# A change to a kernel

A Trainium2 kernel in raw Bass. Each change is traced through the code before it is run; then its result is given, and at the end why.

## The inputs

From the reference program:

~~~python
kernel_name = 'mk_xattn_ffn_d1_seqx_r2_1772a6'
~~~

The reference program's inputs, by name, type and shape:

~~~text
x: float32 [4, 2048, 512]
ctx_1024: float32 [4, 154, 512]
L0_xattn_Wq: float32 [1024, 512]
L0_xattn_Wk: float32 [512, 512]
L0_xattn_Wv: float32 [256, 512]
L0_xattn_Wo: float32 [512, 512]
L0_xattn_lam: float32 []
L0_xattn_g: float32 [512]
L0_ffn_ln1_g: float32 [512]
L0_ffn_ln1_b: float32 [512]
L0_ffn_w1: float32 [2048, 512]
L0_ffn_b1: float32 [2048]
L0_ffn_ln2_g: float32 [2048]
L0_ffn_ln2_b: float32 [2048]
L0_ffn_w2: float32 [512, 2048]
L0_ffn_b2: float32 [512]
~~~

## The kernel

This version passes the check below. Parts that the changes do not touch are left out, as marked.

~~~python
import math
from contextlib import ExitStack
import concourse.bass as bass
from concourse import mybir
F32 = mybir.dt.float32
F16 = mybir.dt.float16
ALU = mybir.AluOpType
ACT = mybir.ActivationFunctionType
AX = mybir.AxisListType
P = 128
D = 512
KD = D // P
BATCH, T, S = 4, 2048, 154
H, KV, DH = 16, 8, 32
HID = 2048
JH = HID // P
TB = 512
TT = TB // P
NBLK = BATCH * T // TB
BLK_PER_BATCH = T // TB
UNITS = 2 * H
KUNITS = 2 * KV
QM = UNITS * DH // P
UPT = P // DH
SR = S - P
# ... lines 26 to 42 left out
QATT, QEARLY = 4, 7
# ... lines 44 to 46 left out
X_HI_AT = {6: (0,), 7: (1,), 8: (2,), 9: (3,)}
X_LO_AT = {7: (0,), 8: (1,), 9: (2,), 10: (3,)}
# ... lines 49 to 62 stand in the diff
SUMS_BY_ACT, SUMS_BY_DVE = {17: 0, 19: 2, 20: 4, 22: 5, JH * 2: 7}, {18: 1, 20: 3, JH * 2: 6, JH * 2 + 1: 8}
VECTORS_AT = (1, 2, 3, 5, 6)
# ... lines 65 to 74 left out
def wait(eng, sem, c, per, k):
    if isinstance(c, int) and c * per + k <= 0:
        return
    eng.wait_ge(sem, c * per + k)
# ... lines 79 to 83 left out
def build(nc, x, ctx, wq, wk, wv, wo, lam, g, ln1_g, ln1_b, w1, b1, ln2_g, ln2_b, w2, b2, out):
    x_blk = x.rearrange("b t d -> (b t) d").rearrange("(c s p) d -> c p s d", s=TT, p=P)
# ... lines 86 to 88 left out
    VM = KV * DH
    with ExitStack() as es:
        def sb(name, shape, dt):
            return es.enter_context(nc.sbuf_tensor(name, shape, dt))
        def sem(name):
            return es.enter_context(nc.semaphore(name))
        ps = es.enter_context(nc.psum_tensor("ps", [P, 8, 512], F32))
        B_SREST, B_Q, B_O, B_L = 4, 5, 6, 7
        def row_bank(c, tb):
            return B_O + tb % 2
        def ffn_bank(tt):
            return 2 + tt if tt < 2 else B_Q
        def value_banks(gi):
            return (B_SREST, TT - 1) if gi == QM - 1 else (B_O, B_L)
# ... lines 103 to 114 stand in the diff
        vec_src = [(b1, JH), (ln2_g, JH), (ln2_b, JH), (g, KD), (ln1_g, KD), (ln1_b, KD)]
        NV = sum(n for _, n in vec_src)
        vec_cols = sb("vec_cols", [P, NV], F32)
# ... lines 118 to 122 left out
        wscale, wstep = sb("wscale", [P, 2], F32), sb("wstep", [P, 2], F32)
        b1ln16 = sb("b1ln16", [P, KD, 2], F16)
        g2_row, out_const = sb("g2_row", [P, D], F32), sb("out_const", [P, D], F32)
# ... lines 126 to 145 left out
        x_in = probs_raw[:, 0:TT * D].rearrange("p (s d) -> p s d", s=TT)
# ... lines 147 to 149 left out
        def x_split(tt):
            at = 4 * TB + tt * D if tt < 2 else 8 * TB + (tt - 2) * D
            return probs_raw[:, at:at + D].bitcast(F16).rearrange("p (e d) -> p e d", e=2)
# ... lines 153 to 159 stand in the diff
        p16 = sb("p16", [P, 2, 2, TB], F16)
        p16_raw = p16[:].rearrange("p a b t -> p (a b t)").bitcast(F32)
        ln2_rows, pick = p16_raw[0:4, 2 * P:2 * P + D], p16_raw[0:4, 0:2 * P].rearrange("p (e n) -> p e n", e=2)
        rows16 = sb("rows16", [P, 2, KD, TB], F16)
        x_in0 = rows16[:].rearrange("p e k t -> p (e k t)").bitcast(F32).rearrange("p (s d) -> p s d", s=TT)
# ... lines 165 to 167 left out
        attn_raw = sb("attn_raw", [P, 9 * TB], F32)
# ... lines 169 to 171 left out
        xhat = attn_raw[:, 0:TT * D].rearrange("p (s d) -> p s d", s=TT)
        gelu_t = attn_raw[:, 0:NG * TB].rearrange("p (b t) -> p b t", b=NG)
        gsq_t = attn_raw[:, NG * TB:2 * NG * TB].rearrange("p (b t) -> p b t", b=NG)
# ... lines 175 to 181 stand in the diff
        v_new = [attn_raw[:, at:at + 3 * TB // 2] for at in (6 * TB, 15 * TB // 2, 0, 3 * TB // 2)]
        v_first, v_second = attn_raw[:, 6 * TB:], attn_raw[:, 0:3 * TB]
        bias_sums = attn_raw[:, 8 * TB:8 * TB + 4 * JH].rearrange("p (e j) -> p e j", e=2)
        krows = k_att[0:2]
        ln2_16 = sb("ln2_16", [P, 2, 2, JH], F16)
        stats = sb("stats", [P, 2, TT, 6], F32)
# ... lines 188 to 196 left out
        s_ident0, s_ident, s_consts = sem("ident_zero"), sem("ident_ready"), sem("consts_ready")
        s_vec, s_vect, s_vecc = sem("vectors_loaded"), sem("vectors_transposed"), sem("vectors_copied")
        s_w = [sem(f"ffn_weights_loaded{n}") for n in range(W_PIECES)]
        s_stage = [sem(f"stage_loaded{n}") for n in range(NSTG)]
        s_tile, s_tile_hi, s_tile_out = sem("tile_transposed"), sem("tile_hi"), sem("tile_out")
        s_gcol = sem("g_scaled")
        s_kv, s_k_hi, s_k_lo = sem("kv_product"), sem("k_hi"), sem("k_lo")
        s_kst, s_vst = sem("k_stored"), [sem("v_stored0"), sem("v_stored1")]
        s_krst, s_vnew = sem("key_rows_stored"), sem("v_new")
# ... lines 206 to 212 stand in the diff
            "x_in_loaded", "x_res_loaded", "k_att_loaded", "v_att_loaded"))
        s_st1, s_ag1, s_var1, s_rstd1, s_xhat1 = (sem(n) for n in (
            "ln1_stats", "ln1_aggr", "ln1_var", "ln1_rstd", "ln1_rows"))
        s_off1 = sem("ln1_offsets")
        s_xt, s_xt_hi, s_xt_lo = sem("x_transposed"), sem("x_hi"), sem("x_lo")
        s_xr_hi, s_xr32, s_xr_lo, s_xd = sem("x_rows_hi"), sem("x_rows_f32"), sem("x_rows_lo"), sem("x_rows_transposed")
        s_q, s_q_hi, s_q_lo = sem("q_product"), sem("q_hi"), sem("q_lo")
        s_pair_seen = sem("q_pair_seen")
        s_qst = [sem("even_pair_stacked"), sem("odd_pair_stacked")]
        s_t, s_tmax, s_nmhi, s_nmlo, s_nmt, s_nmc, s_nmst = (sem(n) for n in (
            "row_scores", "row_max", "negmax_hi", "negmax_lo", "negmax_transposed", "negmax_copied", "negmax_stacked"))
        s_s, s_p, s_r_hi, s_r_lo, s_pv, s_ol1, s_o2, s_ol2, s_inv, s_att = (sem(n) for n in (
            "scores", "probs", "rest_probs_hi", "rest_probs_lo", "values_done", "first_copied", "second_values_read", "second_read", "inverse_sum", "attn_ready"))
        s_q32, s_y, s_out, s_diff = sem("q_copied"), sem("ffn_out_read"), sem("out_ready"), sem("attn_unscaled")
        s_att_hi, s_att_lo, s_sq, s_sqsum = sem("attn_hi"), sem("attn_lo"), sem("attn_square"), sem("attn_square_sum")
# ... lines 228 to 230 left out
        s_ht, s_ht_hi, s_ht_lo = sem("h_transposed"), sem("h_hi"), sem("h_lo")
        s_f1, s_gelu, s_gsq, s_gg_hi, s_gg_lo, s_acc = (sem(n) for n in (
            "hidden", "gelu", "gelu_square", "gelu_hi", "gelu_lo", "gelu_summed"))
        s_f2, s_sums, s_gln, s_rstd4, s_const = (sem(n) for n in (
            "ffn_out", "gelu_sums", "gelu_ln_step", "gelu_rstd", "const_added"))
        s_stored = [sem(f"out_stored{tt}") for tt in range(TT)]
        s_gstep, s_gscaled = sem("gelu_ln_small_step"), sem("gelu_ln_scaled")
# ... lines 238 to 242 left out
        N_KV_TILES = 2 * BATCH + D // P + VM // P
        KGRP = [(m, pair) for m in range(KUNITS * DH // P) for pair in range(BATCH // 2)]
        NTERN = 2 * JH
# ... lines 246 to 264 stand in the diff
            if r1 <= 14:
                return x_res_raw[:, (r0 - 10) * D:(r1 - 10) * D]
            return p16_raw[:, (r0 - 14) * D:(r1 - 14) * D]
        def weight_piece(g):
            n1 = len(W1_CUTS) - 1
            if g < n1:
                r0, r1 = W1_CUTS[g], W1_CUTS[g + 1]
                dst = w1_region(r0, r1)
                return dst, dst.rearrange("p (r d) -> p r d", d=D), w1.rearrange("(r p) d -> p r d", p=P)[:, r0:r1, :], (0, g)
            r = g - n1
            dst = gg_raw[:, r * HID:(r + 1) * HID]
# ... lines 276 to 286 stand in the diff
            def store_keys(m):
                sp.wait_ge(s_k_lo, 2 * m + 2)
                for c3, e in enumerate((0, 0, 1)):
                    dst = k_store[DH * c3:DH * c3 + DH, UPT * m:UPT * m + UPT, :, :]
                    sp.dma_start(dst.rearrange("d u b s -> u d (b s)"), k16[:, m, e, :, :].rearrange(
                        "p b s -> p (b s)")).then_inc(s_kst, 16)
            def setup():
                for n, (src, rows, _, _) in enumerate(tiles):
                    if n >= NSTG:
                        sp.wait_ge(s_tile, n - NSTG + 1)
                    sp.dma_start(stage[0:rows, n % NSTG, :], src).then_inc(s_stage[n % NSTG], 16)
                    if n == VEC_AT:
                        for at, (src, n_rows) in zip(vec_at, vec_src):
                            sp.dma_start(vec_rows[at:at + n_rows, :], src.rearrange("(k p) -> k p", p=P)).then_inc(s_vec, 16)
                        sp.dma_start(neglam[:], lam.rearrange("(a b) -> a b", a=1).broadcast_to([P, 1])).then_inc(s_vec, 16)
# ... lines 302 to 304 left out
                    for piece in LOADS_AT.get(n, ()):
                        _, dst, src, _ = weight_piece(piece)
# ... lines 307 to 323 left out
            def load_keys(b):
                if b:
                    wait(sp, s_s, b * BLK_PER_BATCH, 2 * QM, 0)
                sp.dma_start(k_att[0:STKM], k_store[:, :, b, :]).then_inc(s_katt, 16)
            def load_values(b):
                if b:
                    wait(sp, s_pv, b * BLK_PER_BATCH, QM, 0)
                sp.dma_start(v_att[:], v_store[b]).then_inc(s_vatt, 16)
            def load_x_in(c):
                if c <= 2:
                    wait(sp, s_xt, c, TT, 0)
                else:
# ... lines 336 to 342 stand in the diff
                sp.dma_start(x_res[:, tt, :], x_blk[c][:, tt, :]).then_inc(s_xres, 16)
            def stack_queries(c, p, before):
                wait(sp, s_q_lo, c, QM, 2 * p + 2)
                if before is not None:
                    sp.sem_inc(s_pair_seen, 1)
                    wait(sp, s_s, before, 2 * QM, 4 * p + 4)
                for i in range(UPT):
                    slots = stack[:, PAIR * p:PAIR * (p + 1), :].rearrange("p (n i) t -> p n i t", n=2)
                    for c3, e in enumerate((0, 1, 0)):
                        sp.dma_start(slots[DH * c3:DH * c3 + DH, :, i, :],
                                     q_pair[p % 2][DH * i:DH * i + DH, :, e, :]).then_inc(s_qst[p % 2], 16)
            def transpose_rows(c):
                wait(sp, s_q, c - 1, QM, QM)
# ... lines 356 to 359 left out
            def stack_maxima(c):
                wait(sp, s_nmc, c, 1, 1)
# ... lines 362 to 364 left out
            def store(c, tt):
                wait(sp, s_out, c, TT, tt + 1)
                sp.dma_start(out_blk[c][:, tt, :], x_res[:, tt, :]).then_inc(s_stored[tt], 16)
            def iteration(i):
                if i:
                    store(i - 1, 0)
                    for tt in range(1, TT):
                        store(i - 1, tt)
# ... lines 373 to 383 stand in the diff
                    load_x_in(i + 2)
                if i + 1 < NBLK and (i + 1) % BLK_PER_BATCH == 0:
                    load_values((i + 1) // BLK_PER_BATCH)
                if i + 1 < NBLK:
                    for p in range(0 if i else QATT // 2, QM // 2):
                        stack_queries(i + 1, p, i)
                    if i + 2 < NBLK:
                        transpose_rows(i + 2)
# ... lines 392 to 401 stand in the diff
            for tt in range(TT):
                store(NBLK - 1, tt)
            for tt in range(TT):
                sp.wait_ge(s_stored[tt], NBLK * 16)
        @block.gpsimd
        def _(pool):
            def setup():
                pool.memset(ident[:], 0.0).then_inc(s_ident0, 1)
# ... lines 410 to 414 left out
            def power(slot, ready, done, c):
                wait(pool, ready, c, 1, 1)
                pool.tensor_tensor(rstd[:, slot, :], var[:, slot, :], neghalf[:], ALU.pow).then_inc(done, 1)
            def power_half(c, n):
                cols = slice(n * TT // 2, (n + 1) * TT // 2)
                wait(pool, s_var3, c, 2, n + 1)
                pool.tensor_tensor(rstd[:, 2, cols], var[:, 2, cols], neghalf[:, cols], ALU.pow).then_inc(s_rstd3, 1)
            def q_lo(c, n):
                wait(pool, s_q_hi, c, QM, n + 1)
                pair = q_pair[n // 2 % 2]
# ... lines 425 to 436 left out
            def add_constant(c, tts):
# ... lines 438 to 440 left out
                for tt in tts:
                    pool.tensor_tensor(x_res[:, tt, :], x_res[:, tt, :], out_const[:], ALU.add).then_inc(s_const, 1)
            def sum_gelu(c, j):
# ... lines 444 to 449 left out
                else:
                    wait(pool, s_acc, c, JH - 1, j - 1)
                    for e, src in ((0, gelu_t), (1, gsq_t)):
                        ins = pool.tensor_tensor(acc[:, e, :], acc[:, e, :], src[:, j % NG, :], ALU.add)
                ins.then_inc(s_acc, 1)
# ... lines 455 to 461 stand in the diff
                        sum_squares(i, n)
                    elif what == "q" and ahead:
# ... lines 464 to 477 left out
                        sum_gelu(i, j)
# ... lines 479 to 487 stand in the diff
            add_constant(NBLK - 1, range(TT))
            power(3, s_gln, s_rstd4, NBLK - 1)
        @block.scalar
        def _(act):
            def setup():
                act.wait_ge(s_consts, 1)
                for n, (_, rows, kind, at) in enumerate(tiles):
                    act.wait_ge(s_tile, n + 1)
                    bank = ps[:, n % 4, :].rearrange("p (k r) -> p k r", k=KD)
                    if kind == "ctx":
                        b, r = at
                        act.copy(ctxT[:, :, b, r:r + rows], bank[:, :, 0:rows]).then_inc(s_tile_hi, 1)
# ... lines 500 to 510 left out
                    for g in keys_beside(n):
                        m, pair = KGRP[g]
# ... lines 513 to 515 left out
                        src = ps[:, 4 + g % 2, 0:2 * S].rearrange("p (b s) -> p b s", b=2)
# ... lines 517 to 519 left out
            def weight_sum(n):
# ... lines 521 to 528 left out
                if n not in range(len(tiles)):
                    act.wait_ge(s_kst, 16 * 3 * KUNITS // UPT)
                    abs_out = attn_raw[:, 4 * TB:6 * TB].bitcast(F16)
                act.activation(abs_out, src, ACT.Abs, accum_out=wabs[:, w, col:col + 1]).then_inc(s_aabs, 1)
            def x_hi(c, tts=range(TT)):
# ... lines 534 to 540 stand in the diff
                if n >= 2:
# ... lines 542 to 544 left out
                act.mul(q32[:, n % 2, :], ps[:, query_bank(c, n), :], 1.0 / WSCALE).then_inc(s_q32, 1)
                wait(act, s_q32, c, QM, n + 1)
                act.copy(q_pair[p % 2][:, n % 2, 0, :], q32[:, n % 2, :]).then_inc(s_q_hi, 1)
            def copy_first(c, gi):
                if gi % 2:
                    return
                wait(act, s_pv, c, QM, gi + 1)
                wait(act, s_ol2, c, KD, gi // 2)
                if gi == 0:
                    wait(act, s_sums, c, 1, 0)
                act.copy(o_first, ps[:, B_O, :])
                act.copy(l_first, ps[:, B_L, :]).then_inc(s_ol1, 1)
# ... lines 557 to 563 stand in the diff
                act.activation(probs[:, buf, 0:2, :], ps[:, 0:2, :], ACT.Exp).then_inc(s_p, 1)
                wait(act, s_s, c, 2 * QM, 2 * gi + 2)
                act.activation(probs[:, buf, 2:5, :], ps[:, 2:5, :], ACT.Exp).then_inc(s_p, 1)
                wait(act, s_p, c, 2 * QM, 2 * gi + 2)
# ... lines 568 to 573 stand in the diff
                elif mp >= 2:
                    wait(act, s_sqsum, c, KD - 1, mp - 1)
                act.activation(attn_sq[:, mp % 2, :], attn[:, mp % 2, :], ACT.Square,
# ... lines 577 to 582 left out
            def gelu(c, j):
# ... lines 584 to 589 left out
                act.activation(gelu_t[:, j % NG, :], ps[:, B_H + j % 2, :], ACT.Gelu, bias=bias1[:, j:j + 1],
                               scale=wstep[:, 0:1]).then_inc(s_gelu, 1)
                wait(act, s_gelu, c, JH, j + 1)
# ... lines 593 to 599 stand in the diff
            def ln1_rows(c, tts):
                wait(act, s_off1, c - 2, 1, 1)
                for tt in tts:
                    act.activation(x_in[:, tt, :], x_in[:, tt, :], ACT.Identity, bias=offset1[:, tt:tt + 1],
                                   scale=rstd[:, 0, tt:tt + 1]).then_inc(s_xr32, 1)
            def x_rows_hi(c, tts):
                for tt in tts:
                    wait(act, s_xr32, c - 2, TT, tt + 1)
                    act.copy(x_split(tt)[:, 0, :], x_in[:, tt, :]).then_inc(s_xr_hi, 1)
            def load_table(function):
                act.activation(table[:, 1:2], table[:, 0:1], function)
            def iteration(i):
                ahead, ahead2 = i < NBLK - 1, i < NBLK - 2
                for what, n in ATTEND if i else FIRST:
# ... lines 614 to 616 left out
                        copy_first(i, n)
# ... lines 618 to 624 stand in the diff
                if ahead:
                    for n in range(QATT, QEARLY):
# ... lines 627 to 651 left out
        def _(dve):
            def vector_columns():
# ... lines 654 to 658 left out
                dve.tensor_scalar(neglam[:], neglam[:], -1.0, None, ALU.mult).then_inc(s_gcol, 1)
            def setup():
                dve.memset(ones[:], 1.0)
                dve.memset(ones_rest[:], 0.0)
# ... lines 663 to 668 stand in the diff
                for i in range(UPT):
# ... lines 670 to 676 stand in the diff
                    if n == N_KV_TILES - 1:
                        vector_columns()
                    if kind == "wq":
                        dve.wait_ge(s_tile_hi, n + 1)
                        cols = slice(at * P, (at + 1) * P)
                        dve.scalar_tensor_tensor(wqT_lo[:, :, cols], bank, WSCALE, wqT_hi[:, :, cols],
                                                 ALU.mult, ALU.subtract).then_inc(s_tile_out, 1)
                    elif kind == "wo":
                        dve.wait_ge(s_tile_hi, n + 1)
                        cols = slice(at * P, (at + 1) * P)
# ... lines 687 to 690 left out
                    for g in keys_beside(n):
                        m, pair = KGRP[g]
                        dve.wait_ge(s_k_hi, g + 1)
                        src = ps[:, 4 + g % 2, 0:2 * S].rearrange("p (b s) -> p b s", b=2)
# ... lines 695 to 702 left out
                    for b in values_beside(n):
# ... lines 704 to 708 left out
                        bank = ps[:, 6 + b % 2, :]
                        dve.tensor_scalar(v_new[b][:, 0:VM], bank[:, 0:VM], OSCALE, None, ALU.mult).then_inc(s_vnew, 1)
                        for e in range(2):
                            if e:
                                dve.wait_ge(s_vnew, 9 * b + 5)
                            for i in range(UPT):
                                rows = slice(DH * i, DH * i + SR)
                                src = bank[rows, VM:2 * VM].rearrange("p (m e d) -> p m e d", e=2, d=DH)[:, :, i // 2, :]
# ... lines 717 to 727 left out
            def weight_scales():
# ... lines 729 to 735 left out
                dve.tensor_tensor(b1ln16[:, :, 1], b1ln_col, b1ln16[:, :, 0], ALU.subtract).then_inc(s_b1ln, 1)
# ... lines 737 to 741 left out
                dve.tensor_reduce(wtotal[:], ps[:, 4, 0:2 * (len(W1_CUTS) - 1)].rearrange("p (w c) -> p w c", w=2), AX.X,
                                  ALU.add).then_inc(s_scale, 1)
                dve.wait_ge(s_scale, 1)
                dve.tensor_scalar(wmean[:], wtotal[:], 1.0 / (HID * D), EPS, ALU.mult, ALU.max).then_inc(s_scale, 1)
                dve.wait_ge(s_scale, 2)
                dve.reciprocal(wscale[:], wmean[:]).then_inc(s_scale, 1)
                dve.wait_ge(s_scale, 3)
                dve.reciprocal(wstep[:], wscale[:]).then_inc(s_scale, 1)
# ... lines 750 to 768 stand in the diff
                dve.wait_ge(s_bias, 3)
                dve.scalar_tensor_tensor(bias1, bias_sums[:, 1, 0:JH], wstep[:, 0:1], bias1, ALU.mult,
                                         ALU.add).then_inc(s_bias, 1)
            def output_vectors(j):
                if j == VECTORS_AT[0]:
# ... lines 774 to 777 left out
                    dve.tensor_scalar(pick[:, 1, :], pick[:, 0, :], -1.0, 1.0, ALU.mult, ALU.add).then_inc(s_pick, 1)
# ... lines 779 to 781 left out
                elif j == VECTORS_AT[4]:
                    dve.wait_ge(s_spread, 1)
                    dve.tensor_copy(g2_row[:], ps[:, 0, :]).then_inc(s_rows, 1)
                    dve.scalar_tensor_tensor(out_const[:], ps[:, 1, :], wstep[:, 1:2], out_const[:], ALU.mult,
                                             ALU.add).then_inc(s_rows, 1)
# ... lines 787 to 793 stand in the diff
                wait(dve, s_st1, c, 1, 1)
                dve.memset(gate[:], 0.0)
                for tt in range(TT):
                    ins = dve.bn_aggr(mv[:, 0, tt, :], stats[:, 0, tt, :])
                ins.then_inc(s_ag1, 1)
                wait(dve, s_ag1, c, 1, 1)
                dve.tensor_scalar(var[:, 0, :], mv[:, 0, :, 1], EPS, None, ALU.add).then_inc(s_var1, 1)
            def ln1_offsets(c):
                wait(dve, s_rstd1, c, 1, 1)
                dve.scalar_tensor_tensor(offset1[:], mv[:, 0, :, 0], -1.0, rstd[:, 0, :], ALU.mult,
                                         ALU.mult).then_inc(s_off1, 1)
# ... lines 805 to 818 stand in the diff
                    wait(dve, s_xr_hi, c - 2, TT, tt + 1)
                    dve.tensor_tensor(x_split(tt)[:, 1, :], x_in[:, tt, :], x_split(tt)[:, 0, :],
# ... lines 821 to 844 left out
            def normalise(c, gi):
                mp = gi // 2
# ... lines 847 to 926 left out
            def add_ffn(c, tt, bank):
# ... lines 928 to 931 left out
                dve.scalar_tensor_tensor(x_res[:, tt, :], ps[:, bank, :], scale_g[:, tt:tt + 1], x_res[:, tt, :],
                                         ALU.mult, ALU.add).then_inc(s_y, 1)
            def add_shift(c, tt):
# ... lines 935 to 938 left out
                dve.scalar_tensor_tensor(x_res[:, tt, :], g2_row[:], shift_g[:, tt:tt + 1], x_res[:, tt, :],
                                         ALU.mult, ALU.add).then_inc(s_out, 1)
# ... lines 941 to 947 stand in the diff
                        rest_lo(i, n)
                    elif what == "v":
# ... lines 950 to 957 stand in the diff
                        add_ffn(i - 1, n, ffn_bank(n))
# ... lines 959 to 982 left out
            for what, n in DVE_PROLOGUE:
                if what == "t":
# ... lines 985 to 1002 stand in the diff
            for i in range(NBLK):
# ... lines 1004 to 1009 left out
        def _(pe):
            def setup():
                pe.wait_ge(s_ident, 2)
                for n, (_, rows, kind, at) in enumerate(tiles):
# ... lines 1014 to 1026 left out
                    for g in keys_beside(n):
                        m, pair = KGRP[g]
# ... lines 1029 to 1036 left out
                    for b in values_beside(n):
# ... lines 1038 to 1042 left out
                        bank = ps[:, 6 + b % 2, :]
# ... lines 1044 to 1055 left out
            def weight_totals():
                pe.wait_ge(s_abs, len(SUMS_BY_DVE))
                pe.wait_ge(s_aabs, len(SUMS_BY_ACT))
                pe.matmul(ps[:, 4, 0:2 * (len(W1_CUTS) - 1)], ones[:], wabs[:].rearrange("p w c -> p (w c)"), start=True,
# ... lines 1060 to 1076 stand in the diff
                wait(pe, s_q32, 0, QM, QM)
# ... lines 1078 to 1089 stand in the diff
                        ins = pe.matmul(ps[0:4, 1, :], ln2_16[:, :, :, n].rearrange("p e h -> p (e h)"), w2T[:, n, :],
                                        start=(n == 0), stop=(n == JH - 1))
# ... lines 1092 to 1098 left out
            def split_product(dst, w_hi, w_lo, r_hi, r_lo, first, last):
                pe.matmul(dst, w_hi, r_hi, start=first, stop=False)
                pe.matmul(dst, w_hi, r_lo, start=False, stop=False)
# ... lines 1102 to 1112 stand in the diff
                wait_rows(pe, s_xt_lo, s_xd, c)
                if c == 0:
                    if n >= 2:
                        wait(pe, s_q32, c, QM, n - 1)
# ... lines 1117 to 1122 stand in the diff
                    wait(pe, s_ol1, c - 1, KD, KD)
                elif 5 <= n < 7:
                    wait(pe, s_mid, c - 1, TT, n - 4)
                elif n == 7:
                    wait(pe, s_q32, c, QM, 6)
                for k in range(KD):
                    cols = slice(m * P, (m + 1) * P)
# ... lines 1130 to 1146 left out
            def transpose_maxima(c):
                wait(pe, s_nmlo, c, 1, 1)
                for tt in range(TT):
                    ins = pe.transpose(ps[:, B_O, 0:TB // 2].bitcast(F16)[:, tt * P:(tt + 1) * P],
                                       negmax16[:, tt, :, :].rearrange("p e u -> p (e u)"), ident16[:])
                ins.then_inc(s_nmt, 1)
            def scores(c, gi):
                if gi == 0:
                    wait(pe, s_nmst, c, 32, 32)
# ... lines 1156 to 1162 stand in the diff
                for i in range(UPT):
                    u = UPT * gi + i
# ... lines 1165 to 1172 left out
            def values(c, gi):
                m, buf = ORDER[gi] % (QM // 2), gi % 2
                b_o, b_l = value_banks(gi)
# ... lines 1176 to 1181 stand in the diff
                    wait(pe, s_o2, c, KD, gi // 2)
                for i in range(UPT):
                    kv = (UPT * m + i) // (H // KV)
                    pe.matmul(ps[DH * i:DH * i + DH, b_o, :], v_att[:, kv * DH:(kv + 1) * DH], probs[:, buf, i, :],
# ... lines 1186 to 1192 stand in the diff
                wait(pe, s_r_lo, c, QM, gi + 1)
                v_hi, v_lo = (v_att[:, VM:].bitcast(F16).rearrange("p (h n) -> p h n", h=2)[:, h, m * P:(m + 1) * P]
# ... lines 1195 to 1204 left out
            def out_projection(c, tt, pairs):
                wait(pe, s_att_lo, c, KD, pairs[-1] + 1)
                cols = slice(tt * P, (tt + 1) * P)
                for k in pairs:
                    ins = split_product(ps[:, tt, :], attn16[:, 0, k, cols], attn16[:, 1, k, cols], woT_hi[:, k, :],
                                        woT_lo[:, k, :], k == 0, k == KD - 1)
                if pairs[-1] == KD - 1:
# ... lines 1212 to 1218 stand in the diff
                    wait(pe, s_y, c - 1, TT, TT)
                for tt in range(TT):
# ... lines 1221 to 1253 left out
            def gelu_sums(c):
# ... lines 1255 to 1258 left out
                        ins = pe.matmul(ps[:, B_H, e * TT + tt:e * TT + tt + 1], acc[:, e, tt * P:(tt + 1) * P],
                                        ones[:, 0:1], start=True, stop=True)
# ... lines 1261 to 1275 stand in the diff
                        ffn_late(i - 1, n, range(JH // 4))
# ... lines 1277 to 1282 left out
                        ffn_late(i - 1, n, range(JH // 2, JH))
# ... lines 1284 to 1293 stand in the diff
                    out_projection(i, tt, (0, 1, 2))
# ... lines 1295 to 1321 left out
            for what, n in PE_PROLOGUE:
# ... lines 1323 to 1330 stand in the diff
                elif what == "a":
# ... lines 1332 to 1361 left out
~~~

## The check

Each version is built for the chip and then run in the instruction-level simulator with its race detector on. The run must end, and the outputs must be finite and agree with the reference within bounds. A version can fail by a data race, a semaphore race, a deadlock, NaN or inf, wrong values, a read of memory that it has not written, or a refusal by the build. The simulator fills memory that was never written with NaN and refuses most reads of bytes that still belong to an earlier tile. The race detector takes semaphore waits and drains, with what follows from them, as order. Queue order serves between TensorE's matmuls and transposes, except in the row-tile case below; on another engine it does not order a compute instruction's write after an earlier compute instruction's read, whatever the distance. It also counts as data races, when nothing orders them, two engines on one PSUM bank and 32-partition quadrant, reads included; two matmuls from different row tiles of one tiling mode into one bank and quadrant; and two Pool instructions in which different Q7 cores both read or both write the same 16 partitions, the cores being counted from each operand's start partition. A wait on an engine's compute instruction covers its earlier compute instructions. Most reads of SBUF or PSUM bytes last written under another tensor's name are refused, padding included.

## Change 1, to the kernel above

~~~diff
--- before.py
+++ after.py
@@ -49,14 +49,15 @@
 def tokens(text):
     return [(w[0], int(w[1:])) for w in text.split()]
 PE_PROLOGUE = tokens("x0 q0 q1 a0 q2 t0 t1 t2 q3 t3 t4 t5 q4 t6 t7 m0 q5 t8 t9 m1 q6 t10 m2 t11 q7 m3 t12 m4 t13 m5 t14 "
-                     "m6 t15 m7 m8 m9 m10 b0 x1 n0")
-DVE_PROLOGUE = tokens("x0 a0 t0 t1 t2 t3 t4 t5 t6 t7 t8 m0 t9 t10 m1 t11 m2 t12 m3 t13 m4 t14 s1 m5 t15 r1 m6 m7 m8 m9 m10 "
-                      "n0 b0 x1 n1")
-ACT_PROLOGUE = tokens("x0 q0 q1 a0 q2 t0 t1 t2 q3 t3 t4 t5 q4 t6 t7 q5 t8 t9 q6 t10 t11 q7 t12 t13 t14 t15 x1")
-POOL_PROLOGUE = tokens("q0 q1 q2 q3 q4 q5 q6 s1 q7")
-FIRST = tokens("q0 w0 s0 w1 s1 w2 v0 w3 s2 w4 v1 w5 s3 w6 v2 w7 s4 w8 a0 v3 w9 s5 w10 v4 q1 s6 a1 v5 q2 s7 q3 w11 v6 w12 a2 w13 "
-               "v7 w14 a3 w15")
-SIGNS_AHEAD = 3
+                     "m6 t15 m7 m8 m9 m10 n0")
+DVE_PROLOGUE = tokens("x0 a0 t0 t1 t2 t3 t4 t5 t6 t7 t8 m0 t9 t10 t11 m1 t12 t13 m2 t14 t15 m3 m4 m5 m6 m7 m8 m9 m10 n0 n1")
+ACT_PROLOGUE = tokens("x0 q0 q1 a0 q2 t0 t1 t2 q3 t3 t4 t5 q4 t6 t7 q5 t8 t9 q6 t10 t11 q7 t12 t13 t14 t15")
+POOL_PROLOGUE = tokens("q0 q1 q2 q3 q4 q5 q6 q7")
+FIRST = tokens("w0 s0 b0 r1 w1 x1 s1 w2 v0 w3 q0 s2 w4 v1 w5 s3 w6 v2 q1 w7 s4 a0 v3 w8 s5 q2 v4 s6 a1 v5 q3 s7 v6 a2 v7 a3 "
+               "w9 w10 w11 w12 w13 w14 w15")
+ROUNDED_AHEAD, SIGNS_AHEAD = 3, 2
+ROUNDER = 1.5 * 2.0 ** 23
+W1_ORDER = (6,) + tuple(n for n in range(16) if n != 6)
 W1_CUTS, W2_PIECES = (0, 4, 8, 10, 14, 16), 4
 W_PIECES = len(W1_CUTS) - 1 + W2_PIECES
 LOADS_AT = {14: (0,), 15: (1,), 16: (2, 3), 17: (4, 5), 18: (6,), 19: (7,), 20: (8,)}
@@ -103,12 +104,15 @@
         def query_bank(c, n):
             if c == 0:
                 return TT - 1 if n % 2 else B_Q
+            if c == 1 and n == 0:
+                return B_Q
             return (B_L, B_Q, B_Q, B_Q, B_L, 0, 1, 0)[n]
         B_H = 4
         wqT_hi, wqT_lo = sb("wqT_hi", [P, KD, 2 * H * DH], F16), sb("wqT_lo", [P, KD, 2 * H * DH], F16)
         woT_hi, woT_lo = sb("woT_hi", [P, KD, D], F16), sb("woT_lo", [P, KD, D], F16)
         w1T, w2T = sb("w1T", [P, KD, HID], F16), sb("w2T", [P, JH, D], F16)
-        ident, ident16, nident16 = sb("ident", [P, P], F32), sb("ident16", [P, P], F16), sb("nident16", [P, P], F16)
+        ident, ident16 = sb("ident", [P, P], F32), sb("ident16", [P, P], F16)
+        rounder = sb("rounder", [P, 1], F32)
         ones, ones_rest = sb("ones", [P, P], F32), sb("ones_rest", [P, P], F16)
         neghalf = sb("neghalf", [P, TT], F32)
         neglam = sb("neglam", [P, 1], F32)
@@ -153,7 +157,6 @@
         xrows16 = part(KD * TB).bitcast(F16).rearrange("p (e k t) -> p e k t", e=2, k=KD)
         x_res_raw = part(TT * D)
         x_res = x_res_raw.rearrange("p (s d) -> p s d", s=TT)
-        signs_late = x_res_raw.bitcast(F16).rearrange("p (n e t) -> p n e t", n=4, e=2)
         gg_raw = part(JH * TB)
         gg16 = gg_raw.bitcast(F16).rearrange("p (j e t) -> p j e t", j=JH, e=2)
         q32 = sb("q32", [P, 2, TB], F32)
@@ -175,7 +178,8 @@
         acc = attn_raw[:, 2 * NG * TB:(2 * NG + 2) * TB].rearrange("p (e t) -> p e t", e=2)
         sq_acc = sb("sq_acc", [P, TB], F32)
         negmaxT = sq_acc[0:2 * UNITS, 0:TB // 2].bitcast(F16)
-        signs = attn_raw[:, 0:8 * TB].bitcast(F16).rearrange("p (n e t) -> p n e t", n=8, e=2)
+        signs = attn_raw[:, 0:8 * TB].bitcast(F16).rearrange("p (n t) -> p n t", n=16)
+        sign_first = g2_row[:, 0:D // 2].bitcast(F16)
         k16 = attn_raw[:, 0:KV * BATCH * SPAD // 2].bitcast(F16).rearrange(
             "p (m e b s) -> p m e b s", m=KUNITS // UPT, e=2, b=BATCH)
         vec_rows = sq_acc[0:NV, 0:P]
@@ -206,7 +210,9 @@
         s_krows, s_v0 = sem("key_rows"), sem("v_cleared")
         s_aabs = sem("abs_summed_by_scalar")
         s_abs, s_abssum, s_scale = sem("abs_summed"), sem("abs_total"), sem("scale_step")
-        s_sign, s_ternT, s_ternC = sem("sign_ready"), sem("ternary_transposed"), sem("ternary_copied")
+        s_round, s_sign, s_ternT, s_ternC = (sem(n) for n in (
+            "weights_rounded", "sign_ready", "ternary_transposed", "ternary_copied"))
+        s_w2 = sem("w2_transposed")
         s_b1ln, s_l2, s_pick, s_lnrow, s_lncopy, s_spread, s_bias, s_rows = (sem(n) for n in (
             "b1ln_split", "ln2_split", "pick_ready", "ln2_product", "ln2_copied", "ln2_spread", "bias_ready", "rows_ready"))
         s_xin, s_xres, s_katt, s_vatt = (sem(n) for n in (
@@ -246,19 +252,21 @@
         NVEC = len(vec_src) + 2
         T_KEYS, T_VALUES = 2 * BATCH + D // P, N_KV_TILES + 2
         TERN_BANK = (0, 1, 2, 4)
+        def x_bank(c, tt):
+            return (B_Q, B_O, B_L, B_Q)[tt] if c else tt
         VEC_AT = N_KV_TILES - 3
         def keys_beside(n):
             return [g for g in range(len(KGRP)) if T_KEYS + g // 2 == n]
         def values_beside(n):
             return [b for b in range(BATCH) if T_VALUES + b == n]
         def ternary_bank(n):
-            return TERN_BANK[n % 4] if n < JH else B_Q
+            return TERN_BANK[n % 4]
         def ternary_out(n):
-            src = ps[:, ternary_bank(n), :].rearrange("p (k r) -> p k r", k=KD)
             if n < JH:
-                return w1T[:, :, n * P:(n + 1) * P], src
+                r = W1_ORDER[n]
+                return w1T[:, :, r * P:(r + 1) * P], ps[:, ternary_bank(n), :].rearrange("p (k r) -> p k r", k=KD)
             q, r = divmod(n - JH, KD)
-            return w2T[:, KD * q:KD * q + KD, r * P:(r + 1) * P], src
+            return w2T[:, KD * q:KD * q + KD, r * P:(r + 1) * P], None
         def w1_region(r0, r1):
             if r1 <= 10:
                 return arena[:, r0 * D:r1 * D]
@@ -276,11 +284,13 @@
             return dst, dst, w2.rearrange("(r p) h -> r p h", p=P)[r], (1, r)
         def natural(n):
             if n < JH:
-                return w1_region(n, n + 1), 0
+                return w1_region(W1_ORDER[n], W1_ORDER[n] + 1), 0
             q, r = divmod(n - JH, KD)
             return gg_raw[:, r * HID + q * D:r * HID + (q + 1) * D], 1
-        def sign_pair(n):
-            return signs[:, (n + 4) % 8] if n < JH else signs_late[:, n % 4]
+        def sign_tile(n):
+            if n < JH:
+                return signs[:, (n + 8) % 16]
+            return natural(n - 1)[0].bitcast(F16)[:, 0:D] if n > JH else sign_first
         block = es.enter_context(nc.Block())
         @block.sync
         def _(sp):
@@ -336,7 +346,10 @@
                     wait(sp, s_xr_lo, c - 2, TT, 0)
                 if c >= 2:
                     wait(sp, s_pv, c - 1, QM, 0)
-                sp.dma_start(x_in if c else x_in0, x_blk[c]).then_inc(s_xin, 16)
+                sp.dma_start(x_in if c >= 2 else x_in0, x_blk[c]).then_inc(s_xin, 16)
+            def transpose_ternary(n):
+                sp.wait_ge(s_sign, n + 1)
+                sp.dma_start_transpose(ternary_out(n)[0], sign_tile(n)).then_inc(s_w2, 16)
             def load_x_res(c, tt):
                 if c:
                     wait(sp, s_stored[tt], c, 16, 0)
@@ -373,11 +386,12 @@
                         load_x_res(i, tt - 1)
                     load_x_res(i, TT - 1)
                 if i == 0:
+                    for n in range(9):
+                        transpose_ternary(JH + n)
                     for p in range(QATT // 2):
                         stack_queries(1, p, 0)
-                    sp.wait_ge(s_ternT, NTERN)
-                    for tt in range(TT):
-                        load_x_res(0, tt)
+                    for n in range(9, JH):
+                        transpose_ternary(JH + n)
                 if i + 1 < NBLK and (i + 1) % BLK_PER_BATCH == 0:
                     load_keys((i + 1) // BLK_PER_BATCH)
                 if i + 2 < NBLK:
@@ -392,10 +406,12 @@
                     stack_maxima(i + 1)
             setup()
             for p in range(QM // 2):
-                if p == 2:
-                    sp.wait_ge(s_sign, 4)
+                stack_queries(0, p, None)
+                if p == 0:
                     load_x_in(1)
-                stack_queries(0, p, None)
+            sp.wait_ge(s_sign, JH - 2)
+            for tt in range(TT):
+                load_x_res(0, tt)
             stack_maxima(0)
             for i in range(NBLK):
                 iteration(i)
@@ -455,7 +471,9 @@
             def iteration(i):
                 ahead, ahead2 = i < NBLK - 1, i < NBLK - 2
                 for what, n in ATTEND if i else FIRST:
-                    if what == "g" and i:
+                    if what == "r":
+                        power(0, s_var1, s_rstd1, n)
+                    elif what == "g" and i:
                         add_constant(i - 1, range(TT))
                         power(3, s_gln, s_rstd4, i - 1)
                     elif what == "a":
@@ -479,9 +497,7 @@
             setup()
             power(0, s_var1, s_rstd1, 0)
             for what, n in POOL_PROLOGUE:
-                if what == "s":
-                    power(0, s_var1, s_rstd1, n)
-                elif what == "q":
+                if what == "q":
                     q_lo(0, n)
             for i in range(NBLK):
                 iteration(i)
@@ -534,7 +550,7 @@
                 for tt in tts:
                     wait(act, s_xt, c, TT, tt + 1)
                     act.copy(xrows16[:, 0, :, tt * P:(tt + 1) * P],
-                             ps[:, tt, :].rearrange("p (k t) -> p k t", k=KD)).then_inc(s_xt_hi, 1)
+                             ps[:, x_bank(c, tt), :].rearrange("p (k t) -> p k t", k=KD)).then_inc(s_xt_hi, 1)
             def q_hi(c, n):
                 p = n // 2
                 wait(act, s_q, c, QM, n + 1)
@@ -557,7 +573,7 @@
             def exponentials(c, gi):
                 buf = gi % 2
                 wait(act, s_s, c, 2 * QM, 2 * gi + 1)
-                if gi == 0 and c < NBLK - 1:
+                if gi == 0 and 0 < c < NBLK - 1:
                     wait_rows(act, s_xt, s_xd, c + 1)
                 if gi >= 2:
                     wait(act, s_pv, c, QM, gi - 1)
@@ -568,6 +584,8 @@
                 act.mul(p16[:, buf, 0, :], probs[:, buf, 4, :], PSCALE).then_inc(s_r_hi, 1)
             def attn_hi(c, mp):
                 wait(act, s_att, c, KD, mp + 1)
+                if c == 0 and mp == 0:
+                    act.wait_ge(s_xt, 2 * TT)
                 act.mul(attn16[:, 0, mp, :], attn[:, mp % 2, :], ASCALE / OSCALE).then_inc(s_att_hi, 1)
                 if mp == 1:
                     wait(act, s_rms, c, 1, 0)
@@ -593,7 +611,22 @@
                 act.activation(gg16[:, j, 0, :], gelu_t[:, j % NG, :], ACT.Identity,
                                scale=g2_col[:, j:j + 1]).then_inc(s_gg_hi, 1)
                 act.activation(gsq_t[:, j % NG, :], gelu_t[:, j % NG, :], ACT.Square).then_inc(s_gsq, 1)
+            def ternary_sign(n):
+                src, _ = natural(n)
+                act.wait_ge(s_round, n + 1)
+                if n == 0:
+                    act.wait_ge(s_kst, 16 * 3 * KUNITS // UPT)
+                elif n in (4, 7):
+                    act.wait_ge(s_vst[n // 7], 16)
+                elif n == 8:
+                    act.wait_ge(s_vst[0], 32)
+                    act.wait_ge(s_vst[1], 32)
+                act.activation(sign_tile(n), src, ACT.Sign, bias=rounder[:, 0:1]).then_inc(s_sign, 1)
             def ternary_copy(n):
+                for ahead in range(SIGNS_AHEAD) if n == 0 else ():
+                    ternary_sign(ahead)
+                if n + SIGNS_AHEAD < JH:
+                    ternary_sign(n + SIGNS_AHEAD)
                 act.wait_ge(s_ternT, n + 1)
                 dst, src = ternary_out(n)
                 act.copy(dst, src).then_inc(s_ternC, 1)
@@ -618,7 +651,9 @@
                     elif what == "a":
                         attn_hi(i, n)
                     elif what == "w":
-                        ternary_copy(JH + n)
+                        ternary_sign(JH + n)
+                    elif what == "x":
+                        x_hi(n)
                     elif what == "q" and ahead:
                         q_hi(i + 1, n)
                 load_table(ACT.Gelu)
@@ -663,6 +698,7 @@
                 dve.memset(krows, MSCALE)
                 dve.memset(k16.rearrange("p m e b s -> p (m e b) s")[:, :, S:SPAD], 0.0)
                 dve.memset(table[:], 0.0)
+                dve.memset(rounder[:], -ROUNDER)
                 dve.memset(wabs[:], 0.0)
                 dve.memset(v_first, 0.0).then_inc(s_v0, 1)
                 dve.wait_ge(s_v0, 1)
@@ -670,7 +706,6 @@
                     dve.memset(ones_rest[DH * i:DH * i + SR, DH * i:DH * i + DH], 1.0 / PSCALE)
                 dve.memset(krows[:, :, S:SPAD], 0.0).then_inc(s_krows, 2)
                 dve.wait_ge(s_ident, 2)
-                dve.tensor_scalar(nident16[:], ident[:], -1.0, None, ALU.mult)
                 dve.tensor_copy(ident16[:], ident[:]).then_inc(s_consts, 1)
                 for n, (_, rows, kind, at) in enumerate(tiles):
                     bank = ps[:, n % 4, :].rearrange("p (k r) -> p k r", k=KD)
@@ -750,19 +785,10 @@
                 dve.wait_ge(s_kst, 16 * 3 * KUNITS // UPT)
             def ternary(n):
                 src, w = natural(n)
-                pair = sign_pair(n)
-                if n in (2, 4):
-                    for half in range(2):
-                        dve.wait_ge(s_vst[half], 16 * (n // 2))
-                if 8 <= n < JH:
-                    dve.wait_ge(s_ternT, n - 7)
-                elif n >= JH + 4:
-                    dve.wait_ge(s_ternT, n - 3)
-                dve.tensor_scalar(pair[:, 0, :], src, wscale[:, w:w + 1], 0.5, ALU.mult, ALU.is_gt)
-                dve.tensor_scalar(pair[:, 1, :], src, wscale[:, w:w + 1], -0.5, ALU.mult, ALU.is_lt).then_inc(s_sign, 1)
+                dve.tensor_scalar(src, src, wscale[:, w:w + 1], ROUNDER, ALU.mult, ALU.add).then_inc(s_round, 1)
             def bias_vector():
                 dve.wait_ge(s_bias, 1)
-                dve.tensor_copy(bias_sums[:, 0, :], ps[:, 3, 0:2 * JH]).then_inc(s_bias, 1)
+                dve.tensor_copy(bias_sums[:, 0, :], ps[:, B_L, 0:2 * JH]).then_inc(s_bias, 1)
                 parts = bias_sums[:, 0, :].rearrange("p (j e) -> p j e", e=2)
                 dve.wait_ge(s_bias, 2)
                 dve.tensor_tensor(bias_sums[:, 1, 0:JH], parts[:, :, 0], parts[:, :, 1], ALU.add).then_inc(s_bias, 1)
@@ -787,7 +813,7 @@
             def ln1_stats(c, tts=range(TT)):
                 wait(dve, s_xin, c, 16, 16)
                 for tt in tts:
-                    ins = dve.bn_stats(stats[:, 0, tt, :], (x_in if c else x_in0)[:, tt, :])
+                    ins = dve.bn_stats(stats[:, 0, tt, :], (x_in if c >= 2 else x_in0)[:, tt, :])
                 if tts[-1] < TT - 1:
                     return
                 ins.then_inc(s_st1, 1)
@@ -805,14 +831,14 @@
             def ln1_rows(c):
                 wait(dve, s_rstd1, c, 1, 1)
                 for tt in range(TT):
-                    rows = (x_in if c else x_in0)[:, tt, :]
+                    rows = (x_in if c >= 2 else x_in0)[:, tt, :]
                     dve.tensor_scalar(rows, rows, mv[:, 0, tt, 0:1], rstd[:, 0, tt:tt + 1],
                                       ALU.subtract, ALU.mult).then_inc(s_xhat1, 1)
             def x_lo(c, tts=range(TT)):
                 for tt in tts:
                     wait(dve, s_xt_hi, c, TT, tt + 1)
                     cols = slice(tt * P, (tt + 1) * P)
-                    dve.tensor_tensor(xrows16[:, 1, :, cols], ps[:, tt, :].rearrange("p (k t) -> p k t", k=KD),
+                    dve.tensor_tensor(xrows16[:, 1, :, cols], ps[:, x_bank(c, tt), :].rearrange("p (k t) -> p k t", k=KD),
                                       xrows16[:, 0, :, cols], ALU.subtract).then_inc(s_xt_lo, 1)
             def x_rows_lo(c, tts):
                 for tt in tts:
@@ -941,7 +967,7 @@
             def iteration(i):
                 ahead, ahead2 = i < NBLK - 1, i < NBLK - 2
                 if i == 0:
-                    for n in range(SIGNS_AHEAD):
+                    for n in range(ROUNDED_AHEAD):
                         ternary(JH + n)
                 for what, n in ATTEND if i else FIRST:
                     if what == "s":
@@ -950,8 +976,15 @@
                         normalise(i, n)
                     elif what == "a":
                         attn_lo(i, n)
-                    elif what == "w" and n + SIGNS_AHEAD < JH:
-                        ternary(JH + n + SIGNS_AHEAD)
+                    elif what == "w" and n + ROUNDED_AHEAD < JH:
+                        ternary(JH + n + ROUNDED_AHEAD)
+                    elif what == "b":
+                        bias_vector()
+                    elif what == "r":
+                        ln1_stats(n)
+                        ln1_rows(n)
+                    elif what == "x":
+                        x_lo(n)
                     elif what == "g" and i:
                         gelu_norm(i - 1)
                     elif what == "y" and i:
@@ -985,18 +1018,12 @@
                     ternary(n)
                 elif what == "a":
                     weight_scales()
-                elif what == "s":
-                    ln1_stats(n)
-                elif what == "r":
-                    ln1_rows(n)
                 elif what == "x":
                     x_lo(n)
-                elif what == "b":
-                    bias_vector()
                 elif what == "m":
                     for tt in range(TT):
                         if n == 0 and tt == 0:
-                            dve.wait_ge(s_sign, 7)
+                            dve.wait_ge(s_sign, 1)
                         row_max(0, n * TT + tt)
                 elif what == "n":
                     copy_maxima(0) if n else split_maxima(0)
@@ -1060,17 +1087,14 @@
                           stop=True).then_inc(s_abssum, 1)
             def ternary(n):
                 pe.wait_ge(s_sign, n + 1)
-                if n >= JH:
-                    pe.wait_ge(s_ternC, n)
-                elif n >= 4:
+                if n >= 4:
                     pe.wait_ge(s_ternC, n - 3)
                 else:
                     pe.wait_ge(s_xt_lo, min(n + 1, TT - 1))
-                pair, bank = sign_pair(n), ternary_bank(n)
+                tile, bank = sign_tile(n), ternary_bank(n)
                 for k in range(KD):
                     cols = slice(k * P, (k + 1) * P)
-                    pe.matmul(ps[:, bank, cols], pair[:, 0, cols], ident16[:], start=True, stop=False)
-                    ins = pe.matmul(ps[:, bank, cols], pair[:, 1, cols], nident16[:], start=False, stop=True)
+                    ins = pe.matmul(ps[:, bank, cols], tile[:, cols], ident16[:], start=True, stop=True)
                 ins.then_inc(s_ternT, 1)
             def bias_vector():
                 pe.wait_ge(s_ternC, JH)
@@ -1078,12 +1102,11 @@
                 pe.wait_ge(s_b1ln, 2)
                 for j in range(JH):
                     for k in range(KD):
-                        ins = pe.matmul(ps[:, 3, 2 * j:2 * j + 2], w1T[:, k, j * P:(j + 1) * P], b1ln16[:, k, :],
+                        ins = pe.matmul(ps[:, B_L, 2 * j:2 * j + 2], w1T[:, k, j * P:(j + 1) * P], b1ln16[:, k, :],
                                         start=(k == 0), stop=(k == KD - 1))
                 ins.then_inc(s_bias, 1)
             def output_vectors(j):
                 if j == VECTORS_AT[1]:
-                    pe.wait_ge(s_ternC, NTERN)
                     pe.wait_ge(s_l2, 2)
                     wait(pe, s_q32, 1, QM, QM)
                     for n in range(JH):
@@ -1102,11 +1125,11 @@
                 return pe.matmul(dst, w_lo, r_hi, start=False, stop=last)
             def x_transposes(c, tts=range(TT)):
                 for tt in tts:
-                    wait(pe, s_xt_lo, c, TT, 0)
+                    wait(pe, s_xt_lo, c, TT, 1 if c and tt == 3 else 0)
                     wait(pe, s_xhat1, c, TT, tt + 1)
-                    rows = (x_in if c else x_in0)[:, tt, :]
+                    rows = (x_in if c >= 2 else x_in0)[:, tt, :]
                     for k in range(KD):
-                        ins = pe.transpose(ps[:, tt, k * P:(k + 1) * P], rows[:, k * P:(k + 1) * P], ident[:])
+                        ins = pe.transpose(ps[:, x_bank(c, tt), k * P:(k + 1) * P], rows[:, k * P:(k + 1) * P], ident[:])
                     ins.then_inc(s_xt, 1)
             def queries(c, n):
                 m = ORDER[n]
@@ -1117,6 +1140,8 @@
                 elif n == 1:
                     if c >= 2:
                         wait(pe, s_y, c - 2, TT, TT)
+                    else:
+                        wait(pe, s_q32, c, QM, n)
                 elif 2 <= n < 4:
                     wait(pe, s_q32, c, QM, n)
                 elif n == 4:
@@ -1156,7 +1181,7 @@
                     if c:
                         wait(pe, s_gln, c - 1, 1, 1)
                         wait(pe, s_y, c - 1, TT, 2)
-                    if c < NBLK - 1:
+                    if 0 < c < NBLK - 1:
                         wait_rows(pe, s_xt_lo, s_xd, c + 1)
                 else:
                     wait(pe, s_p, c, 2 * QM, 2 * gi)
@@ -1176,6 +1201,8 @@
                 wait(pe, s_p, c, 2 * QM, 2 * gi + 2)
                 if gi == 0:
                     pe.wait_ge(s_vatt, 16 * (c // BLK_PER_BATCH + 1))
+                    if c == 0:
+                        wait(pe, s_xt_lo, 1, TT, TT)
                 elif gi % 2 and gi < QM - 1:
                     wait(pe, s_ol1, c, KD, gi // 2 + 1)
                 else:
@@ -1186,7 +1213,7 @@
                               start=True, stop=False)
                 if gi % 2 == 0 and gi > 0:
                     wait(pe, s_ol2, c, KD, gi // 2)
-                if gi == 0 and c < NBLK - 1:
+                if gi == 0 and 0 < c < NBLK - 1:
                     wait(pe, s_q32, c + 1, QM, 1)
                 for i in range(UPT):
                     pe.matmul(ps[DH * i:DH * i + DH, b_l, :], ones[:, 0:DH], probs[:, buf, i, :], start=True, stop=False)
@@ -1212,7 +1239,7 @@
                     ins.then_inc(s_wo, 1)
             def h_transposes(c):
                 if c == 0:
-                    pe.wait_ge(s_ternC, NTERN)
+                    pe.wait_ge(s_w2, 16 * JH)
                 if c < NBLK - 1:
                     wait(pe, s_q32, c + 1, QM, 5)
                 else:
@@ -1261,15 +1288,14 @@
                 ins.then_inc(s_sums, 1)
             def iteration(i):
                 ahead, ahead2 = i < NBLK - 1, i < NBLK - 2
-                tiles_done = queries_done = 0
                 for what, n in ATTEND if i else FIRST:
                     if what == "s":
                         scores(i, n)
-                    elif what == "w":
-                        if queries_done > 1:
-                            wait(pe, s_q32, 1, QM, queries_done)
-                        ternary(JH + n)
-                        tiles_done = n + 1
+                    elif what == "b":
+                        bias_vector()
+                    elif what == "x":
+                        pe.wait_ge(s_bias, 2)
+                        x_transposes(n)
                     elif what == "v":
                         values(i, n)
                     elif what == "e" and i:
@@ -1284,10 +1310,7 @@
                     elif what == "g" and i:
                         gelu_sums(i - 1)
                     elif what == "q" and ahead:
-                        if i == 0 and n:
-                            pe.wait_ge(s_ternC, JH + tiles_done)
                         queries(i + 1, n)
-                        queries_done = n + 1
                 for tt in range(TT):
                     if tt == TT - 1:
                         wait(pe, s_ol2, i, KD, KD)
@@ -1323,8 +1346,6 @@
                 if what == "t":
                     ternary(n)
                 elif what == "x":
-                    if n:
-                        pe.wait_ge(s_bias, 2)
                     x_transposes(n)
                 elif what == "q":
                     queries(0, n)
~~~

### Trace

1. The diff, hunk by hunk.
   - Token lists: `b0`, `x1` and the `ln1` work for block 1 move from the prologues into `FIRST`. New constants `ROUNDED_AHEAD`=3, `ROUNDER`, `W1_ORDER`; `SIGNS_AHEAD` goes from 3 to 2.
   - `query_bank(1, 0)` becomes `B_Q`. `nident16` is dropped and `rounder` [P,1] added. `signs_late` is dropped, `signs` becomes 16 tiles of fp16, and `sign_first` lies in `g2_row`.
   - New semaphores `s_round`, `s_w2`. New `x_bank`, `sign_tile`, `ternary_out`.
   - SP: `load_x_in(1)` targets `x_in0`, `transpose_ternary` does the w2 transposes, and the `x_res` loads move before `stack_maxima(0)`.
   - Pool: the `r` token. Act: `ternary_sign`, `x_hi(1)`, a wait in `attn_hi`. DVE: in-place rounding, `bias_vector` from `B_L`, `r1`, `x1`.
   - PE: one matmul per ternary piece, bias in `B_L`, `x1` in banks 5, 6, 7, 5, and new waits in `queries`, `scores`, `values`, `h_transposes`.

2. Arithmetic of the new ternary form. DVE writes `src*wscale + ROUNDER` in fp32, with ROUNDER = 1.5·2^23, where the spacing is 1. The result is ROUNDER plus the nearest integer, and a half goes to even, so 0.5 gives 0, as the old `is_gt` did. Act takes `Sign` with bias -ROUNDER, which gives -1, 0 or 1. `rounder` is memset in DVE setup before `s_consts`, which Act waits for. This closes.

3. W1 order and `x_res`. `W1_ORDER` is 6, 0..5, 7..15. The `x_res` region holds rows 10 to 13, which are tiles n = 10..13. SP waits `s_sign` ≥ 14 before `load_x_res(0)`, so signs 0..13 are done. DVE rounded the same tiles before those signs. This closes.

4. DVE in-place rounding against the absolute sums. `weight_totals` waits `s_abs` and `s_aabs`, and DVE's scale chain comes after that product. All earlier reads of the weights are therefore ordered before the rounding. `ternary_out(n)[1]` is `None` for w2, but only `ternary_copy` for n < JH and the DMA (element 0) use the function. Both close.

5. Banks of `x1`. PE order is s0, b0, x1, s1. `bias_vector` waits `s_q32` up to QM and writes bank 7. `x` waits `s_bias` ≥ 2, which is DVE's copy out of bank 7. tt=0 writes bank 5, tt=1 bank 6, tt=2 bank 7. tt=3 reuses bank 5 after `wait(pe, s_xt_lo, 1, 4, 1)`, that is ≥ 5, and `x_lo` of tt=0 itself waits for `s_xt_hi`. `values(0,0)` waits `s_xt_lo` ≥ 8 before writing banks 6 and 7. No bank conflict is found here.

6. Could this order deadlock? DVE runs w0, s0, b0, r1, w1, x1. `r1` needs `s_rstd1` ≥ 2 from Pool, whose `r1` follows s0. Act runs w0, s0, w1, x1, s1, and w1 needs only `s_round` ≥ 18, issued by DVE before `FIRST` (three rounded ahead). PE's tt=3 needs the tt=0 copies by Act and DVE, which both sit in x1. No cycle appears.

7. `sign_tile` for w2. For n > JH it returns `natural(n - 1)[0].bitcast(F16)[:, 0:D]`, the first 256 fp32 columns of the previous tile. Tile JH+2 is q=0, r=2, so `gg_raw[:, 4096:4608]`. Tile JH+3 is signed into `gg_raw[:, 4096:4352]`, the bytes that sign(JH+2) reads. Both instructions are Act's: `act.activation(sign_tile(n), src, ACT.Sign, ...)`. Is the write ordered after the read?

8. For n ≥ JH, `ternary_sign(n)` is printed whole, and its only applicable wait is `act.wait_ge(s_round, n + 1)`. The increment comes from DVE's `ternary(n)`, which is now a single `tensor_scalar` with no wait. DVE runs three tiles ahead, so its value does not depend on `s_sign(n-1)`. That wait orders Act after DVE's rounding and says nothing about Act's previous read.

9. Which intervening waits help? At w1 → x1 → s1 → w2, `exponentials` waits `s_p` ≥ 2·gi+2, an increment by Act itself issued after sign(JH+1). A wait on an engine's compute instruction covers its earlier compute instructions, so w1 before w2 is ordered. The same holds for w0 before w1 through s0.

10. At w2 → v0 → w3, Act runs only `copy_first(0, 0)` in between. It waits `s_pv` ≥ 1; its `s_ol2` and `s_sums` thresholds are 0 and are skipped. `values(0,0)` depends on `s_p` ≥ 2, `s_r_lo` ≥ 1 and `s_xt_lo` ≥ 8. All of the Act increments behind these come from s0 and x1, before w2. PE's s1, if ordered before `values`, needs only Act's s0 results. Nothing requires sign(JH+2) to have finished before sign(JH+3) writes.

11. The tail of `FIRST` makes the gap plainer: w9 to w15 run back to back on Act. sign(JH+9) reads `natural(JH+9)` = q=2, r=1, `gg_raw[:, 3072:3584]`. sign(JH+10) writes `gg_raw[:, 3072:3328]` with only `s_round` ≥ 27 between them. The last trip, sign(JH+15), writes into tile JH+14 (q=3, r=2, from column 5632) in the same way. SP waits on `s_sign`, but Act never waits for SP or for `s_sign`.

12. Does Act's queue order serve instead? The Trainium skill's PSUM page calls the ScalarE queue strict FIFO, which is an issue order. The check states that, outside TensorE, queue order does not order a write after an earlier read at any distance. Values may come out right, since the earlier read starts first, but the pair counts as a data race.

13. The writes of sign tiles against the other readers. The DMA of tile n reads `natural(n-1)`, which DVE rounded earlier and which no later sign writes again. `h_transposes(0)` waits `s_w2` ≥ 256, the full count of 16 transposes, before the gelu path reuses `gg_raw`. All transposes are issued from SP, one stream, so the corruption the Trainium skill's DMA page describes does not arise. The destination `w2T[:, 4q:4q+4, r*128:...]` is fp16 and 128 partitions. Whether the builder takes its three dimensions is not shown.

14. Weighing. The only fault found is the unordered Act read and Act write over `gg_raw`, first at w2/w3, again at w4/w5 and then throughout w9..w15. It rests on printed lines and does not depend on the schedule. The 3-D transpose destination is the only open point that could fail earlier, at the build. The forecast is a data race report.

Verdict before the run: it fails with a data race (chance of passing: 24 in 100).

### Result

The version failed with a data race.

~~~text
PsumBankConflict: PSUM bank conflict (core 0): PE WRITE(ps) and the earlier Activation READ(ps) both use PSUM bank 1, partitions 0-31, and nothing orders them: the earlier instruction is Activation instruction #101 and engine PE is only synchronized with Activation instructions through #100.
Prior Instruction I-3478 : ACT TensorCopy wait:S[ternary_transposed]>=14 out=[dt.float16@w1T_set+1664:[[8192, 128], [2048, 4], [1, 128]]] in=[dt.float32@ps_set+512:[[4096, 128], [1, 512]]]  update:S[ternary_copied]++1
Current Instruction I-13454 :  PE Matmult out=[dt.float32@ps_set+512:[[4096, 128], [1, 512]]] in=[dt.float16@stack_raw_set+512:[[16384, 98], [1, 512]], dt.float16@k_att_set:[[2560, 98], [1, 128]]] start_tensor_calc=True stop_tensor_calc=True tile_size=(128, 128) tile_position=(0, 0)  update:S[scores]++1
~~~

## Trying a fix

The message: PE's `scores` matmul writes bank 1, unordered after Activation #101, which reads it. That copy waits `ternary_transposed` >= 14, so it is `ternary_copy(13)`, from `TERN_BANK[1]`, bank 1. PE's last `ternary(15)` waits `s_sign` >= 16, which covers Act through #100, and `s_ternC` >= 12. Copies 13 to 15, in banks 1, 2 and 4, stay open. Change 1 put `b0`, whose `bias_vector` waits `s_ternC` >= `JH`, after `s0`, and its `if 0 < c < NBLK - 1:` took the row wait out of block 0. The repair must put all sixteen copies before `scores(0, 0)`. A wait there keeps the new token order. Steps 5 and 9 missed this. Step 7's unordered write on Act over `gg_raw` is also mended, with a wait on `s_sign`.

~~~diff
--- before.py
+++ after.py
@@ -622,4 +622,6 @@
                     act.wait_ge(s_vst[0], 32)
                     act.wait_ge(s_vst[1], 32)
+                if n > JH:
+                    act.wait_ge(s_sign, n)
                 act.activation(sign_tile(n), src, ACT.Sign, bias=rounder[:, 0:1]).then_inc(s_sign, 1)
             def ternary_copy(n):
@@ -1182,4 +1184,6 @@
                         wait(pe, s_gln, c - 1, 1, 1)
                         wait(pe, s_y, c - 1, TT, 2)
+                    else:
+                        pe.wait_ge(s_ternC, JH)
                     if 0 < c < NBLK - 1:
                         wait_rows(pe, s_xt_lo, s_xd, c + 1)
~~~

`s_ternC` >= 16 orders every Act read of banks 0, 1, 2 and 4 before the first scores. All copies stand in Act's prologue and need only PE's prologue, so no cycle arises. `s_sign` >= n means that the previous sign has finished before its source bytes are overwritten, and counts only Act's own earlier work. The remaining risk is a later fault hidden so far, in left-out aliases or in the transposing DMAs; passing is somewhat more likely than not. Chance of passing: 64 in 100.

The patched version passed the check.

The pass confirms the `s_ternC` wait as the cure for the reported conflict; the patched version was not run on a chip. The `s_sign` wait was not tested alone. It orders each w2 sign on Act after the one before; for some pairs, such as the two in step 9, other waits do so already. "Steps 5 and 9 missed this" is false of step 9, which weighs only Act's signs. "need only PE's prologue" is false: the signs also wait for `s_round` and `s_kst`.

## Why change 1 failed

The rule comes from the check: two engines' accesses to one PSUM bank and 32-partition quadrant, reads included, must be ordered by waits or drains, or by what follows from them. Before the change `b0` stood in `PE_PROLOGUE`, so its wait for all 16 copies came ahead of `s0`.

A chip could be harmed: scores could overwrite ternary weights not yet copied, and the Trainium skill's PSUM page says that such a collision raises `PSUM_COLLISION`, with wrong reads.

The trace in hindsight. The forecast was right, but by a wrong cause: steps 7 to 12 decided it with Act's own read and write in `gg_raw`, while the message names a PSUM bank between Act and PE. Step 5 examined only the `x1` banks and passed over the `s_ternC` wait that moved with `b0`. Step 14 is false in "is the only open point that could fail earlier": `scores(0, 0)` meets the unordered copy before the `gg_raw` pair at w2/w3. Step 1 is false in two details: `ternary_out` is changed, not new, and change 1 adds no wait to `scores`, where it only narrows a condition to `0 < c < NBLK - 1`. Step 11's "Act never waits for SP" holds only of the tail: `ternary_sign(0)` waits for `s_kst`, which SP's key stores increment. The `gg_raw` pair was not reported, and no run shows whether the checker flags it; the patched version orders it with `act.wait_ge(s_sign, n)`. The build went through, which settles step 13's doubt about the transpose destination.

To carry over. When a change moves a block later on one engine, list the waits inside it and check every instruction that now runs before it for bytes, or a PSUM bank and quadrant, that those waits had protected and nothing else orders.
